# A change to a kernel

A Trainium2 kernel in Tile for eight cores. Each change is traced through the code before it is run; then its result is given, and at the end why.

## The inputs

From the reference program:

~~~python
kernel_name = 'mk_seq_preln_d1_jaxref_r4_d8db09'
~~~

The reference program's inputs, by name, type and shape, before any split over the cores:

~~~text
L0_attn_x: bfloat16 [8, 1024, 512]
L0_attn_W_to_kv: bfloat16 [128, 512]
L0_attn_W_compress: bfloat16 [64, 128]
L0_attn_ln_gamma: bfloat16 [64]
L0_attn_ln_beta: bfloat16 [64]
L0_attn_W_q_comp: bfloat16 [64, 64]
L0_attn_W_kv_comp: bfloat16 [128, 64]
L0_attn_W_comp2lat: bfloat16 [128, 64]
L0_attn_W_out_res: bfloat16 [512, 128]
L0_attn_b_out_res: bfloat16 [512]
L0_ffn_W1: bfloat16 [2048, 512]
L0_ffn_W2: bfloat16 [512, 2048]
L0_ffn_W3: bfloat16 [2048, 512]
~~~

## The kernel

This version passes the check below.

~~~python
import math
import ml_dtypes
import numpy as np
import concourse.bass as bass
from concourse import mybir
BF = mybir.dt.bfloat16
F32 = mybir.dt.float32
ALU = mybir.AluOpType
ACTF = mybir.ActivationFunctionType
AX = mybir.AxisListType
T, D, H, C = 1024, 512, 2048, 64
NT = T // 128
CHUNKS = [(0, 512), (512, 512)]
def input_shard_spec():
    eight = ("core_a", "core_b", "hbm")
    return {
        "L0_attn_x": (eight, None, None),
        "L0_ffn_W1": (eight, None),
        "L0_ffn_W3": (eight, None),
        "L0_ffn_W2": (eight, None),
    }
def _hadamard(n):
    h = np.ones((1, 1), np.float32)
    while h.shape[0] < n:
        h = np.block([[h, h], [h, -h]])
    return h
def _consts():
    ident = np.eye(128, dtype=np.float32)
    t = np.arange(128)
    mask = np.where(t[None, :] <= t[:, None], 0.0, -1e30).astype(np.float32)
    had = _hadamard(128)
    dsum = np.concatenate([np.eye(64), np.eye(64)], 0).astype(np.float32)
    rot = np.zeros((64, 64), np.float32)
    for f in range(32):
        rot[f + 32, f] = -1.0
        rot[f, f + 32] = 1.0
    pk = np.zeros((128, 128), np.float32)
    pk[:64] = np.concatenate([np.eye(64), rot], 1)
    pq = pk / 8.0
    c = np.concatenate([ident, mask, had, dsum, pk, pq], 1)
    inv = 1.0 / 10000.0 ** (np.arange(0, C, 2, dtype=np.float32) / C)
    fr = np.arange(T, dtype=np.float32)[:, None] * inv[None, :].astype(np.float32)
    cos = np.concatenate([np.cos(fr), np.cos(fr)], 1).T
    sin = np.concatenate([np.sin(fr), np.sin(fr)], 1).T
    tab = np.concatenate([cos, sin], 0)
    return c.astype(ml_dtypes.bfloat16), tab.astype(ml_dtypes.bfloat16)
def kernel(tc, ins, outs):
    nc = tc.nc
    x = ins["L0_attn_x"]
    out = outs[0]
    V, S, G, PE = nc.vector, nc.scalar, nc.gpsimd, nc.tensor
    c_np, tab_np = _consts()
    c_d = nc.inline_tensor(c_np, name="kconsts")
    tab_d = nc.inline_tensor(tab_np, name="kropetab")
    from contextlib import ExitStack
    es = ExitStack()
    with es:
        cst = es.enter_context(tc.sbuf_pool(name="cst", bufs=1))
        wk = es.enter_context(tc.sbuf_pool(name="wk", bufs=2))
        mmp = es.enter_context(tc.psum_pool(name="mmp", bufs=4))
        sp = es.enter_context(tc.psum_pool(name="sp", bufs=1))
        trp = es.enter_context(tc.psum_pool(name="trp", bufs=2))
        W1g = cst.tile([128, 8, 4, 256], BF, name="W1g")
        W3g = cst.tile([128, 8, 4, 256], BF, name="W3g")
        W2g = cst.tile([128, 8, 16, 64], BF, name="W2g")
        ev = [cst.tile([128, 8, 512], BF, name=f"ev{i}") for i in range(NT)]
        cc = es.enter_context(
            tc.collective(
                replica_groups=[list(range(8))],
                shared_outs=[W1g[:], W3g[:], W2g[:]] + [e[:] for e in ev],
                sems=3 + NT,
            )
        )
        cs = cst.tile([128, c_np.shape[1]], BF, name="cs")
        nc.sync.dma_start(out=cs[:], in_=c_d[:, :])
        ident, mask, had = cs[:, 0:128], cs[:, 128:256], cs[:, 256:384]
        dsum = cs[:, 384:448]
        pk, pq = cs[0:64, 448:576], cs[0:64, 576:704]
        xt = [cst.tile([128, 512], BF, name=f"x{i}") for i in range(NT)]
        for i in range(4):
            nc.sync.dma_start(out=xt[i][:], in_=x[0, i * 128:(i + 1) * 128, :])
        wtk = cst.tile([128, 512], BF, name="wtk")
        nc.scalar.dma_start(out=wtk[:], in_=ins["L0_attn_W_to_kv"][:, :])
        wcp = cst.tile([64, 128], BF, name="wcp")
        nc.scalar.dma_start(out=wcp[:], in_=ins["L0_attn_W_compress"][:, :])
        w13 = []
        for nm in ("L0_ffn_W1", "L0_ffn_W3"):
            w = cst.tile([128, 2, 512], BF, name=nm)
            nc.scalar.dma_start(out=w[:], in_=ins[nm].rearrange("(a p) d -> p a d", p=128))
            w13.append(w)
        wq = cst.tile([64, 64], BF, name="wq")
        nc.scalar.dma_start(out=wq[:], in_=ins["L0_attn_W_q_comp"][:, :])
        wkv = cst.tile([64, 2, 64], BF, name="wkv")
        nc.scalar.dma_start(
            out=wkv[:], in_=ins["L0_attn_W_kv_comp"].rearrange("(a p) c -> p a c", p=64)
        )
        gam = cst.tile([64, 1], BF, name="gam")
        nc.scalar.dma_start(out=gam[:], in_=ins["L0_attn_ln_gamma"].rearrange("(p o) -> p o", o=1))
        GB = cst.tile([64, 65], BF, name="GB")
        nc.scalar.dma_start(
            out=GB[:, 64:65], in_=ins["L0_attn_ln_beta"].rearrange("(p o) -> p o", o=1)
        )
        tab = cst.tile([128, T], BF, name="tab")
        nc.scalar.dma_start(out=tab[:], in_=tab_d[:, :])
        for i in range(4, 8):
            nc.sync.dma_start(out=xt[i][:], in_=x[0, i * 128:(i + 1) * 128, :])
        w2 = cst.tile([64, 2048], BF, name="w2", tag="hC")
        nc.sync.dma_start(out=w2[:], in_=ins["L0_ffn_W2"][:, :])
        wo = cst.tile([128, 4, 128], BF, name="wo")
        nc.sync.dma_start(
            out=wo[:], in_=ins["L0_attn_W_out_res"].rearrange("(a p) l -> p a l", p=128)
        )
        wcl = cst.tile([128, 64], BF, name="wcl")
        nc.sync.dma_start(out=wcl[:], in_=ins["L0_attn_W_comp2lat"][:, :])
        Gaug = cst.tile([65, 512], BF, name="Gaug")
        nc.sync.dma_start(
            out=Gaug[64:65, :], in_=ins["L0_attn_b_out_res"].rearrange("(o d) -> o d", o=1)
        )
        pw = cst.tile([128, 8], F32, name="pw")
        G.memset(pw[:], -0.5)
        wm = cst.tile([128, 6], F32, name="wm")
        V.bn_stats(out=wm[:], in_=wtk[:])
        wmv = cst.tile([128, 2], F32, name="wmv")
        V.bn_aggr(out=wmv[:], in_=wm[:])
        wtc = cst.tile([128, 512], BF, name="wtc")
        V.tensor_scalar(out=wtc[:], in0=wtk[:], scalar1=wmv[:, 0:1], scalar2=None, op0=ALU.subtract)
        wcT = trp.tile([128, 64], BF, name="wcT", tag="tr")
        PE.transpose(wcT[:], wcp[:], cs[0:64, 0:64])
        wcs = cst.tile([128, 64], F32, name="wcs")
        wcsum = cst.tile([128, 1], F32, name="wcsum")
        S.activation(out=wcs[:], in_=wcT[:], func=ACTF.Copy, accum_out=wcsum[:])
        wcmean = cst.tile([128, 1], F32, name="wcmean")
        V.tensor_scalar(out=wcmean[:], in0=wcsum[:], scalar1=1.0 / 64, scalar2=None, op0=ALU.mult)
        wcc = cst.tile([128, 64], BF, name="wcc")
        V.tensor_scalar(out=wcc[:], in0=wcs[:], scalar1=wcmean[:], scalar2=None, op0=ALU.subtract)
        AT = cst.tile([128, 4, 65], BF, name="AT")
        G.memset(AT[:], 1.0)
        aps = mmp.tile([128, 4, 64], F32, name="aps", tag="mm")
        for k in range(4):
            PE.matmul(aps[:, k, :], lhsT=wtc[:, k * 128:(k + 1) * 128], rhs=wcc[:], start=True, stop=True)
        V.tensor_copy(out=AT[:, :, 0:64], in_=aps[:])
        xT = [wk.tile([128, 4, 128], BF, name=f"xT{i}", tag="xT") for i in range(NT)]
        sq = cst.tile([128, NT], F32, name="sq")
        chT = [cst.tile([65, 512], BF, name=f"chT{h}") for h in range(2)]
        qr = [cst.tile([64, 512], BF, name=f"qr{h}") for h in range(2)]
        kr = cst.tile([64, T], BF, name="kr")
        va = cst.tile([128, NT, 65], BF, name="va")
        def front(h):
            c0 = mmp.tile([128, 4, 65], F32, name="c0", tag="mm")
            for a in range(4):
                i = 4 * h + a
                tp = trp.tile([128, 4, 128], BF, name="tp", tag="tr")
                for k in range(4):
                    PE.transpose(tp[:, k, :], xt[i][:, k * 128:(k + 1) * 128], ident)
                V.tensor_copy(out=xT[i][:], in_=tp[:])
                junk = wk.tile([128, 512], BF, name="junk", bufs=1)
                S.activation(out=junk[:], in_=xt[i][:], func=ACTF.Square, accum_out=sq[:, i:i + 1])
                for k in range(4):
                    PE.matmul(c0[:, a, :], lhsT=xT[i][:, k, :], rhs=AT[:, k, :], start=(k == 0), stop=(k == 3))
            c0s = wk.tile([128, 4, 65], F32, name="c0s")
            V.tensor_copy(out=c0s[:], in_=c0[:])
            cq = wk.tile([128, 4, 64], F32, name="cq")
            V.tensor_tensor(out=cq[:], in0=c0s[:, :, 0:64], in1=c0s[:, :, 0:64], op=ALU.mult)
            v0 = wk.tile([128, 4], F32, name="v0")
            V.tensor_reduce(out=v0[:], in_=cq[:], axis=AX.X, op=ALU.add)
            mn = wk.tile([128, 4], F32, name="mn")
            G.tensor_scalar(out=mn[:], in0=c0s[:, :, 64], scalar1=1.0 / 512, scalar2=None, op0=ALU.mult)
            m2 = wk.tile([128, 4], F32, name="m2")
            G.tensor_tensor(out=m2[:], in0=mn[:], in1=mn[:], op=ALU.mult)
            vx = wk.tile([128, 4], F32, name="vx")
            G.tensor_scalar(out=vx[:], in0=sq[:, 4 * h:4 * h + 4], scalar1=1.0 / 512, scalar2=1e-5, op0=ALU.mult, op1=ALU.add)
            vd = wk.tile([128, 4], F32, name="vd")
            G.tensor_tensor(out=vd[:], in0=vx[:], in1=m2[:], op=ALU.subtract)
            ve = wk.tile([128, 4], F32, name="ve")
            G.tensor_scalar(out=ve[:], in0=vd[:], scalar1=1e-5, scalar2=None, op0=ALU.mult)
            vt = wk.tile([128, 4], F32, name="vt")
            V.scalar_tensor_tensor(out=vt[:], in0=v0[:], scalar=1.0 / 64, in1=ve[:], op0=ALU.mult, op1=ALU.add)
            rr = wk.tile([128, 4], F32, name="rr")
            G.tensor_tensor(out=rr[:], in0=vt[:], in1=pw[:, 0:4], op=ALU.pow)
            chn = wk.tile([128, 4, 65], BF, name="chn")
            G.memset(chn[:, :, 64:65], 1.0)
            for a in range(4):
                V.tensor_scalar(out=chn[:, a, 0:64], in0=c0s[:, a, 0:64], scalar1=rr[:, a:a + 1], scalar2=None, op0=ALU.mult)
            ct = trp.tile([65, 512], BF, name="ct", tag="tr")
            for a in range(4):
                PE.transpose(ct[:, a * 128:(a + 1) * 128], chn[:, a, :], ident)
            S.copy(out=chT[h][:], in_=ct[:])
            for nm, off, dst in (("q", 0, qr[h][:]), ("k", 128, kr[:, h * 512:(h + 1) * 512])):
                ps = mmp.tile([128, 512], F32, name=nm + "ps", tag="mm")
                PE.matmul(ps[:], lhsT=Waug[:, off:off + 128], rhs=chT[h][:], start=True, stop=True)
                sb = wk.tile([128, 512], BF, name=nm + "sb")
                V.tensor_tensor(out=sb[:], in0=ps[:], in1=tab[:, h * 512:(h + 1) * 512], op=ALU.mult)
                p2 = mmp.tile([64, 512], F32, name=nm + "p2", tag="mm")
                PE.matmul(p2[:], lhsT=dsum, rhs=sb[:], start=True, stop=True)
                S.copy(out=dst, in_=p2[:])
            vp = mmp.tile([128, 4, 65], F32, name="vp", tag="mm")
            for a in range(4):
                PE.matmul(vp[:, a, :], lhsT=chT[h][:, a * 128:(a + 1) * 128], rhs=Waug[:, 256:321], start=True, stop=True)
            S.copy(out=va[:, 4 * h:4 * h + 4, :], in_=vp[:])
        Waug = cst.tile([65, 321], BF, name="Waug")
        G.memset(Waug[:, 320:321], 0.0)
        G.memset(Waug[64:65, 320:321], 1.0)
        gamf = cst.tile([64, 1], F32, name="gamf")
        G.tensor_copy(out=gamf[:], in_=gam[:])
        V.tensor_scalar(out=GB[:, 0:64], in0=cs[0:64, 0:64], scalar1=gamf[:], scalar2=None, op0=ALU.mult)
        wtp = mmp.tile([64, 320], F32, name="wtp", tag="mm")
        PE.matmul(wtp[:, 0:128], lhsT=wq[:], rhs=pq, start=True, stop=True)
        PE.matmul(wtp[:, 128:256], lhsT=wkv[:, 0, :], rhs=pk, start=True, stop=True)
        PE.matmul(wtp[:, 256:320], lhsT=wkv[:, 1, :], rhs=cs[0:64, 0:64], start=True, stop=True)
        wts = cst.tile([64, 320], BF, name="wts")
        S.copy(out=wts[:], in_=wtp[:])
        wap = mmp.tile([65, 320], F32, name="wap", tag="mm")
        PE.matmul(wap[:], lhsT=GB[:], rhs=wts[:], start=True, stop=True)
        S.copy(out=Waug[:, 0:320], in_=wap[:])
        wTb = cst.tile([128, 2, 4, 256], BF, name="wTb", tag="hD")
        for n, (w, dst) in enumerate(zip(w13, (W1g, W3g))):
            wT = wTb[:, n]
            for a in range(2):
                tp = trp.tile([128, 4, 128], BF, name="tpw", tag="tr")
                for k in range(4):
                    PE.transpose(tp[:, k, :], w[:, a, k * 128:(k + 1) * 128], ident)
                S.copy(out=wT[:, :, a * 128:(a + 1) * 128], in_=tp[:])
            inc = cc.remote_dma_broadcast_einops(dst[:], wT, remote_sem=cc.sems[n], repeat="R p k h -> S p R k h")
            cc.wait_inc(cc.sems[n], inc, acquire=[dst[:]])
        front(0)
        w2T = cst.tile([128, 16, 64], BF, name="w2T")
        for b in range(2):
            tp = trp.tile([128, 8, 64], BF, name="tp2", tag="tr")
            for a in range(8):
                PE.transpose(tp[:, a, :], w2[:, (8 * b + a) * 128:(8 * b + a + 1) * 128], cs[0:64, 0:64])
            S.copy(out=w2T[:, 8 * b:8 * b + 8, :], in_=tp[:])
        bf0 = cst.tile([128, 16, 64], F32, name="bf0", tag="hA")
        bf1 = cst.tile([128, 16, 64], F32, name="bf1", tag="hB")
        for b in range(2):
            hp = mmp.tile([128, 8, 64], F32, name="hp", tag="mm")
            PE.matmul(hp[:], lhsT=had, rhs=w2T[:, 8 * b:8 * b + 8, :], start=True, stop=True)
            S.mul(out=bf0[:, 8 * b:8 * b + 8, :], in_=hp[:], mul=1.0 / math.sqrt(H))
        w2f = cst.tile([128, 16, 64], BF, name="w2f")
        src, dst = bf0, bf1
        for s, st in enumerate((8, 4, 2, 1)):
            if s == 3:
                dst = w2f
            sv = src[:].rearrange("p (a b c) d -> p a b (c d)", b=2, c=st)
            dv = dst[:].rearrange("p (a b c) d -> p a b (c d)", b=2, c=st)
            G.tensor_tensor(out=dv[:, :, 0, :], in0=sv[:, :, 0, :], in1=sv[:, :, 1, :], op=ALU.add)
            G.tensor_tensor(out=dv[:, :, 1, :], in0=sv[:, :, 0, :], in1=sv[:, :, 1, :], op=ALU.subtract)
            src, dst = dst, src
        inc = cc.remote_dma_broadcast_einops(W2g[:], w2f[:], remote_sem=cc.sems[2], repeat="R p k h -> S p R k h")
        cc.wait_inc(cc.sems[2], inc, acquire=[W2g[:]])
        wop = trp.tile([128, 512], BF, name="wop", tag="tr")
        for a in range(4):
            PE.transpose(wop[:, a * 128:(a + 1) * 128], wo[:, a, :], ident)
        woT = cst.tile([128, 512], BF, name="woT")
        S.copy(out=woT[:], in_=wop[:])
        gp = mmp.tile([64, 512], F32, name="gp", tag="mm")
        PE.matmul(gp[:], lhsT=wcl[:], rhs=wtk[:], start=True, stop=False)
        PE.matmul(gp[:], lhsT=wcl[:], rhs=woT[:], start=False, stop=True)
        S.copy(out=Gaug[0:64, :], in_=gp[:])
        x1 = [cst.tile([128, 512], BF, name=f"x1_{i}") for i in range(NT)]
        xnT = [cst.tile([128, 4, 512], BF, name=f"xnT{c}") for c in range(len(CHUNKS))]
        def attn(i):
            n = (i + 1) * 128
            sps = sp.tile([128, 1024], F32, name="sps", tag="sps")
            lhs = qr[i // 4][:, (i % 4) * 128:(i % 4 + 1) * 128]
            for b in range(0, n, 512):
                e = min(b + 512, n)
                last = e == n
                PE.matmul(sps[:, b:e], lhsT=lhs, rhs=kr[:, b:e], start=True, stop=not last)
                if last:
                    PE.matmul(sps[:, n - 128:n], lhsT=ident, rhs=mask, start=False, stop=True)
            nm = wk.tile([128, 1], F32, name="nm")
            V.tensor_reduce(out=nm[:], in_=sps[:, 0:n], axis=AX.X, op=ALU.max, negate=True)
            P = wk.tile([128, 1024], BF, name="P")
            l = wk.tile([128, 1], F32, name="l")
            S.activation(out=P[:, 0:n], in_=sps[:, 0:n], func=ACTF.Exp, bias=nm[:], accum_out=l[:])
            rl = wk.tile([128, 1], F32, name="rl")
            V.reciprocal(out=rl[:], in_=l[:])
            pt = trp.tile([128, 8, 128], BF, name="pt", tag="tr")
            for j in range(i + 1):
                PE.transpose(pt[:, j, :], P[:, j * 128:(j + 1) * 128], ident)
            PT = wk.tile([128, 8, 128], BF, name="PT")
            V.tensor_copy(out=PT[:, 0:i + 1, :], in_=pt[:, 0:i + 1, :])
            op = mmp.tile([65, 128], F32, name="op", tag="mm")
            for j in range(i + 1):
                PE.matmul(op[:], lhsT=va[:, j, :], rhs=PT[:, j, :], start=(j == 0), stop=(j == i))
            oT = wk.tile([65, 128], BF, name="oT")
            S.copy(out=oT[:], in_=op[:])
            gp = mmp.tile([128, 512], F32, name="gpo", tag="mm")
            PE.matmul(gp[:], lhsT=oT[:], rhs=Gaug[:], start=True, stop=True)
            V.scalar_tensor_tensor(out=x1[i][:], in0=gp[:], scalar=rl[:], in1=xt[i][:], op0=ALU.mult, op1=ALU.add)
            st = wk.tile([128, 6], F32, name="st")
            V.bn_stats(out=st[:], in_=x1[i][:])
            mv = wk.tile([128, 2], F32, name="mv")
            V.bn_aggr(out=mv[:], in_=st[:])
            vv = wk.tile([128, 1], F32, name="vv")
            G.tensor_scalar(out=vv[:], in0=mv[:, 1:2], scalar1=1e-5, scalar2=None, op0=ALU.add)
            rs = wk.tile([128, 1], F32, name="rs")
            G.tensor_tensor(out=rs[:], in0=vv[:], in1=pw[:, 0:1], op=ALU.pow)
            xn = wk.tile([128, 512], BF, name="xn")
            V.tensor_scalar(out=xn[:], in0=x1[i][:], scalar1=mv[:, 0:1], scalar2=rs[:], op0=ALU.subtract, op1=ALU.mult)
            tp = trp.tile([128, 4, 128], BF, name="tpx", tag="tr")
            for k in range(4):
                PE.transpose(tp[:, k, :], xn[:, k * 128:(k + 1) * 128], ident)
            S.copy(out=xnT[i // 4][:, :, (i % 4) * 128:(i % 4 + 1) * 128], in_=tp[:])
        for i in range(4):
            attn(i)
        front(1)
        for i in range(4, 8):
            attn(i)
        hidt = [[cst.tile([128, 4, 512], BF, name=f"hid{c}_{h}", tag="h" + "ABCD"[h]) for h in range(4)] for c in range(2)]
        hid = [[hidt[c][h // 4][:, h % 4, :] for h in range(16)] for c in range(2)]
        for c, (t0, tn) in enumerate(CHUNKS):
            for h in range(16):
                gps = mmp.tile([128, 512], F32, name="gps", tag="mm")
                ups = mmp.tile([128, 512], F32, name="ups", tag="mm")
                for W, ps in ((W1g, gps), (W3g, ups)):
                    for k in range(4):
                        PE.matmul(ps[:], lhsT=W[:, h // 2, k, (h % 2) * 128:(h % 2 + 1) * 128], rhs=xnT[c][:, k, :], start=(k == 0), stop=(k == 3))
                sg = wk.tile([128, 512], BF, name="sg")
                S.activation(out=sg[:], in_=gps[:], func=ACTF.Silu)
                V.tensor_tensor(out=hid[c][h], in0=sg[:], in1=ups[:], op=ALU.mult)
            for a in range(tn // 128):
                i = t0 // 128 + a
                ops = mmp.tile([128, 512], F32, name="ops", tag="mm")
                for h in range(16):
                    PE.matmul(ops[:], lhsT=hid[c][h][:, a * 128:(a + 1) * 128], rhs=W2g[:, :, h, :], start=(h == 0), stop=(h == 15))
                y = wk.tile([128, 512], BF, name="y", bufs=3)
                V.tensor_tensor(out=y[:], in0=ops[:], in1=x1[i][:], op=ALU.add)
                inc = cc.remote_dma_broadcast_einops(ev[i][:], y[:], remote_sem=cc.sems[3 + i], repeat="R p f -> S p R f")
                cc.wait_inc(cc.sems[3 + i], inc, acquire=[ev[i][:]])
                nc.sync.dma_start(out=out[:, i * 128:(i + 1) * 128, :].rearrange("r p f -> p r f"), in_=ev[i][:])
~~~

## The check

Each version is built for the chip and then run in the instruction-level simulator with its race detector on. The run must end, and the outputs must be finite and agree with the reference within bounds. A version can fail by a data race, a semaphore race, a deadlock, NaN or inf, wrong values, a read of memory that it has not written, or a refusal by the build. The simulator fills memory that was never written with NaN and refuses most reads of bytes that still belong to an earlier tile. Tile gives a tile its slot at its first write; tiles of one tag take their slots in the order in which the code first writes them, while other ready work may be reordered; a deadlock over slots is found when the kernel is built. The race detector takes semaphore waits and drains, with what follows from them, as order. Queue order serves between TensorE's matmuls and transposes, except in the row-tile case below; on another engine it does not order a compute instruction's write after an earlier compute instruction's read, whatever the distance. It also counts as data races, when nothing orders them, two engines on one PSUM bank and 32-partition quadrant, reads included; two matmuls from different row tiles of one tiling mode into one bank and quadrant; and two Pool instructions in which different Q7 cores both read or both write the same 16 partitions, the cores being counted from each operand's start partition. A wait on an engine's compute instruction covers its earlier compute instructions. Most reads of SBUF or PSUM bytes last written under another tensor's name are refused, padding included.

## Change 1, to the kernel above

~~~diff
--- before.py
+++ after.py
@@ -10,7 +10,9 @@
 AX = mybir.AxisListType
 T, D, H, C = 1024, 512, 2048, 64
 NT = T // 128
-CHUNKS = [(0, 512), (512, 512)]
+CW = 256
+NC = T // CW
+GROUPS = [(0, 1), (2, 3), (4, 5, 6, 7)]
 def input_shard_spec():
     eight = ("core_a", "core_b", "hbm")
     return {
@@ -37,7 +39,7 @@
     pk = np.zeros((128, 128), np.float32)
     pk[:64] = np.concatenate([np.eye(64), rot], 1)
     pq = pk / 8.0
-    c = np.concatenate([ident, mask, had, dsum, pk, pq], 1)
+    c = np.concatenate([ident, pk, pq, dsum, mask, had, -had], 1)
     inv = 1.0 / 10000.0 ** (np.arange(0, C, 2, dtype=np.float32) / C)
     fr = np.arange(T, dtype=np.float32)[:, None] * inv[None, :].astype(np.float32)
     cos = np.concatenate([np.cos(fr), np.cos(fr)], 1).T
@@ -53,279 +55,329 @@
     c_d = nc.inline_tensor(c_np, name="kconsts")
     tab_d = nc.inline_tensor(tab_np, name="kropetab")
     from contextlib import ExitStack
-    es = ExitStack()
-    with es:
+    with ExitStack() as es:
         cst = es.enter_context(tc.sbuf_pool(name="cst", bufs=1))
         wk = es.enter_context(tc.sbuf_pool(name="wk", bufs=2))
-        mmp = es.enter_context(tc.psum_pool(name="mmp", bufs=4))
-        sp = es.enter_context(tc.psum_pool(name="sp", bufs=1))
+        mmp = es.enter_context(tc.psum_pool(name="mmp", bufs=6))
         trp = es.enter_context(tc.psum_pool(name="trp", bufs=2))
-        W1g = cst.tile([128, 8, 4, 256], BF, name="W1g")
-        W3g = cst.tile([128, 8, 4, 256], BF, name="W3g")
+        WP = [cst.tile([128, 8, 2, 4, 128], BF, name=f"WP{b}") for b in range(2)]
         W2g = cst.tile([128, 8, 16, 64], BF, name="W2g")
         ev = [cst.tile([128, 8, 512], BF, name=f"ev{i}") for i in range(NT)]
         cc = es.enter_context(
             tc.collective(
                 replica_groups=[list(range(8))],
-                shared_outs=[W1g[:], W3g[:], W2g[:]] + [e[:] for e in ev],
+                shared_outs=[WP[0][:], WP[1][:], W2g[:]] + [e[:] for e in ev],
                 sems=3 + NT,
             )
         )
+        def mm(shape, name):
+            return mmp.tile(shape, F32, name=name, tag="mm")
+        def tr(shape, name):
+            return trp.tile(shape, BF, name=name, tag="tr")
+        wtk = cst.tile([128, 512], BF, name="wtk")
+        nc.sync.dma_start(out=wtk[:], in_=ins["L0_attn_W_to_kv"][:, :])
         cs = cst.tile([128, c_np.shape[1]], BF, name="cs")
-        nc.sync.dma_start(out=cs[:], in_=c_d[:, :])
-        ident, mask, had = cs[:, 0:128], cs[:, 128:256], cs[:, 256:384]
-        dsum = cs[:, 384:448]
-        pk, pq = cs[0:64, 448:576], cs[0:64, 576:704]
-        xt = [cst.tile([128, 512], BF, name=f"x{i}") for i in range(NT)]
-        for i in range(4):
-            nc.sync.dma_start(out=xt[i][:], in_=x[0, i * 128:(i + 1) * 128, :])
-        wtk = cst.tile([128, 512], BF, name="wtk")
-        nc.scalar.dma_start(out=wtk[:], in_=ins["L0_attn_W_to_kv"][:, :])
+        nc.scalar.dma_start(out=cs[:, 0:448], in_=c_d[:, 0:448])
+        ident, pk, pq, dsum = cs[:, 0:128], cs[0:64, 128:256], cs[0:64, 256:384], cs[:, 384:448]
+        mask, had, nhad = cs[:, 448:576], cs[:, 576:704], cs[:, 704:832]
         wcp = cst.tile([64, 128], BF, name="wcp")
         nc.scalar.dma_start(out=wcp[:], in_=ins["L0_attn_W_compress"][:, :])
-        w13 = []
-        for nm in ("L0_ffn_W1", "L0_ffn_W3"):
-            w = cst.tile([128, 2, 512], BF, name=nm)
-            nc.scalar.dma_start(out=w[:], in_=ins[nm].rearrange("(a p) d -> p a d", p=128))
-            w13.append(w)
+        xb = cst.tile([128, NT, 512], BF, name="xb")
+        xr = x[0].rearrange("(i p) d -> p i d", p=128)
+        xt = [xb[:, i, :] for i in range(NT)]
+        nc.sync.dma_start(out=xb[:, 0:2, :], in_=xr[:, 0:2, :])
+        w13 = cst.tile([128, 2, 2, 512], BF, name="w13", tag="hA")
+        for n, nm in enumerate(("L0_ffn_W1", "L0_ffn_W3")):
+            nc.sync.dma_start(out=w13[:, n], in_=ins[nm].rearrange("(a p) d -> p a d", p=128))
         wq = cst.tile([64, 64], BF, name="wq")
-        nc.scalar.dma_start(out=wq[:], in_=ins["L0_attn_W_q_comp"][:, :])
+        G.dma_start(out=wq[:], in_=ins["L0_attn_W_q_comp"][:, :])
         wkv = cst.tile([64, 2, 64], BF, name="wkv")
-        nc.scalar.dma_start(
-            out=wkv[:], in_=ins["L0_attn_W_kv_comp"].rearrange("(a p) c -> p a c", p=64)
-        )
+        G.dma_start(out=wkv[:], in_=ins["L0_attn_W_kv_comp"].rearrange("(a p) c -> p a c", p=64))
         gam = cst.tile([64, 1], BF, name="gam")
-        nc.scalar.dma_start(out=gam[:], in_=ins["L0_attn_ln_gamma"].rearrange("(p o) -> p o", o=1))
+        G.dma_start(out=gam[:], in_=ins["L0_attn_ln_gamma"].rearrange("(p o) -> p o", o=1))
         GB = cst.tile([64, 65], BF, name="GB")
-        nc.scalar.dma_start(
-            out=GB[:, 64:65], in_=ins["L0_attn_ln_beta"].rearrange("(p o) -> p o", o=1)
-        )
+        G.dma_start(out=GB[:, 64:65], in_=ins["L0_attn_ln_beta"].rearrange("(p o) -> p o", o=1))
+        nc.sync.dma_start(out=xb[:, 2:4, :], in_=xr[:, 2:4, :])
         tab = cst.tile([128, T], BF, name="tab")
-        nc.scalar.dma_start(out=tab[:], in_=tab_d[:, :])
-        for i in range(4, 8):
-            nc.sync.dma_start(out=xt[i][:], in_=x[0, i * 128:(i + 1) * 128, :])
+        nc.sync.dma_start(out=tab[:], in_=tab_d[:, :])
+        nc.sync.dma_start(out=xb[:, 4:8, :], in_=xr[:, 4:8, :])
+        nc.sync.dma_start(out=cs[:, 448:832], in_=c_d[:, 448:832])
         w2 = cst.tile([64, 2048], BF, name="w2", tag="hC")
         nc.sync.dma_start(out=w2[:], in_=ins["L0_ffn_W2"][:, :])
         wo = cst.tile([128, 4, 128], BF, name="wo")
-        nc.sync.dma_start(
-            out=wo[:], in_=ins["L0_attn_W_out_res"].rearrange("(a p) l -> p a l", p=128)
-        )
+        nc.sync.dma_start(out=wo[:], in_=ins["L0_attn_W_out_res"].rearrange("(a p) l -> p a l", p=128))
         wcl = cst.tile([128, 64], BF, name="wcl")
         nc.sync.dma_start(out=wcl[:], in_=ins["L0_attn_W_comp2lat"][:, :])
         Gaug = cst.tile([65, 512], BF, name="Gaug")
-        nc.sync.dma_start(
-            out=Gaug[64:65, :], in_=ins["L0_attn_b_out_res"].rearrange("(o d) -> o d", o=1)
-        )
+        nc.sync.dma_start(out=Gaug[64:65, :], in_=ins["L0_attn_b_out_res"].rearrange("(o d) -> o d", o=1))
         pw = cst.tile([128, 8], F32, name="pw")
         G.memset(pw[:], -0.5)
+        AT = cst.tile([128, 4, 65], BF, name="AT")
+        G.memset(AT[:], 1.0)
+        Waug = cst.tile([65, 321], BF, name="Waug")
+        G.memset(Waug[:, 320:321], 0.0)
+        G.memset(Waug[64:65, 320:321], 1.0)
+        chn = [cst.tile([128, len(g), 65], BF, name=f"chn{gi}") for gi, g in enumerate(GROUPS)]
+        for t in chn:
+            G.memset(t[:, :, 64:65], 1.0)
         wm = cst.tile([128, 6], F32, name="wm")
         V.bn_stats(out=wm[:], in_=wtk[:])
         wmv = cst.tile([128, 2], F32, name="wmv")
         V.bn_aggr(out=wmv[:], in_=wm[:])
         wtc = cst.tile([128, 512], BF, name="wtc")
         V.tensor_scalar(out=wtc[:], in0=wtk[:], scalar1=wmv[:, 0:1], scalar2=None, op0=ALU.subtract)
-        wcT = trp.tile([128, 64], BF, name="wcT", tag="tr")
+        wcT = tr([128, 64], "wcT")
         PE.transpose(wcT[:], wcp[:], cs[0:64, 0:64])
-        wcs = cst.tile([128, 64], F32, name="wcs")
-        wcsum = cst.tile([128, 1], F32, name="wcsum")
-        S.activation(out=wcs[:], in_=wcT[:], func=ACTF.Copy, accum_out=wcsum[:])
-        wcmean = cst.tile([128, 1], F32, name="wcmean")
-        V.tensor_scalar(out=wcmean[:], in0=wcsum[:], scalar1=1.0 / 64, scalar2=None, op0=ALU.mult)
+        wcst = cst.tile([128, 6], F32, name="wcst")
+        V.bn_stats(out=wcst[:], in_=wcT[:])
+        wcmv = cst.tile([128, 2], F32, name="wcmv")
+        V.bn_aggr(out=wcmv[:], in_=wcst[:])
         wcc = cst.tile([128, 64], BF, name="wcc")
-        V.tensor_scalar(out=wcc[:], in0=wcs[:], scalar1=wcmean[:], scalar2=None, op0=ALU.subtract)
-        AT = cst.tile([128, 4, 65], BF, name="AT")
-        G.memset(AT[:], 1.0)
-        aps = mmp.tile([128, 4, 64], F32, name="aps", tag="mm")
+        V.tensor_scalar(out=wcc[:], in0=wcT[:], scalar1=wcmv[:, 0:1], scalar2=None, op0=ALU.subtract)
+        aps = mm([128, 4, 64], "aps")
         for k in range(4):
             PE.matmul(aps[:, k, :], lhsT=wtc[:, k * 128:(k + 1) * 128], rhs=wcc[:], start=True, stop=True)
-        V.tensor_copy(out=AT[:, :, 0:64], in_=aps[:])
-        xT = [wk.tile([128, 4, 128], BF, name=f"xT{i}", tag="xT") for i in range(NT)]
-        sq = cst.tile([128, NT], F32, name="sq")
-        chT = [cst.tile([65, 512], BF, name=f"chT{h}") for h in range(2)]
-        qr = [cst.tile([64, 512], BF, name=f"qr{h}") for h in range(2)]
-        kr = cst.tile([64, T], BF, name="kr")
-        va = cst.tile([128, NT, 65], BF, name="va")
-        def front(h):
-            c0 = mmp.tile([128, 4, 65], F32, name="c0", tag="mm")
-            for a in range(4):
-                i = 4 * h + a
-                tp = trp.tile([128, 4, 128], BF, name="tp", tag="tr")
+        S.copy(out=AT[:, :, 0:64], in_=aps[:])
+        wTb = cst.tile([128, 2, 2, 4, 128], BF, name="wTb", tag="hB")
+        for b in range(2):
+            for n in range(2):
+                tp = tr([128, 4, 128], "tpw")
                 for k in range(4):
-                    PE.transpose(tp[:, k, :], xt[i][:, k * 128:(k + 1) * 128], ident)
-                V.tensor_copy(out=xT[i][:], in_=tp[:])
-                junk = wk.tile([128, 512], BF, name="junk", bufs=1)
-                S.activation(out=junk[:], in_=xt[i][:], func=ACTF.Square, accum_out=sq[:, i:i + 1])
-                for k in range(4):
-                    PE.matmul(c0[:, a, :], lhsT=xT[i][:, k, :], rhs=AT[:, k, :], start=(k == 0), stop=(k == 3))
-            c0s = wk.tile([128, 4, 65], F32, name="c0s")
-            V.tensor_copy(out=c0s[:], in_=c0[:])
-            cq = wk.tile([128, 4, 64], F32, name="cq")
-            V.tensor_tensor(out=cq[:], in0=c0s[:, :, 0:64], in1=c0s[:, :, 0:64], op=ALU.mult)
-            v0 = wk.tile([128, 4], F32, name="v0")
-            V.tensor_reduce(out=v0[:], in_=cq[:], axis=AX.X, op=ALU.add)
-            mn = wk.tile([128, 4], F32, name="mn")
-            G.tensor_scalar(out=mn[:], in0=c0s[:, :, 64], scalar1=1.0 / 512, scalar2=None, op0=ALU.mult)
-            m2 = wk.tile([128, 4], F32, name="m2")
-            G.tensor_tensor(out=m2[:], in0=mn[:], in1=mn[:], op=ALU.mult)
-            vx = wk.tile([128, 4], F32, name="vx")
-            G.tensor_scalar(out=vx[:], in0=sq[:, 4 * h:4 * h + 4], scalar1=1.0 / 512, scalar2=1e-5, op0=ALU.mult, op1=ALU.add)
-            vd = wk.tile([128, 4], F32, name="vd")
-            G.tensor_tensor(out=vd[:], in0=vx[:], in1=m2[:], op=ALU.subtract)
-            ve = wk.tile([128, 4], F32, name="ve")
-            G.tensor_scalar(out=ve[:], in0=vd[:], scalar1=1e-5, scalar2=None, op0=ALU.mult)
-            vt = wk.tile([128, 4], F32, name="vt")
-            V.scalar_tensor_tensor(out=vt[:], in0=v0[:], scalar=1.0 / 64, in1=ve[:], op0=ALU.mult, op1=ALU.add)
-            rr = wk.tile([128, 4], F32, name="rr")
-            G.tensor_tensor(out=rr[:], in0=vt[:], in1=pw[:, 0:4], op=ALU.pow)
-            chn = wk.tile([128, 4, 65], BF, name="chn")
-            G.memset(chn[:, :, 64:65], 1.0)
-            for a in range(4):
-                V.tensor_scalar(out=chn[:, a, 0:64], in0=c0s[:, a, 0:64], scalar1=rr[:, a:a + 1], scalar2=None, op0=ALU.mult)
-            ct = trp.tile([65, 512], BF, name="ct", tag="tr")
-            for a in range(4):
-                PE.transpose(ct[:, a * 128:(a + 1) * 128], chn[:, a, :], ident)
-            S.copy(out=chT[h][:], in_=ct[:])
-            for nm, off, dst in (("q", 0, qr[h][:]), ("k", 128, kr[:, h * 512:(h + 1) * 512])):
-                ps = mmp.tile([128, 512], F32, name=nm + "ps", tag="mm")
-                PE.matmul(ps[:], lhsT=Waug[:, off:off + 128], rhs=chT[h][:], start=True, stop=True)
-                sb = wk.tile([128, 512], BF, name=nm + "sb")
-                V.tensor_tensor(out=sb[:], in0=ps[:], in1=tab[:, h * 512:(h + 1) * 512], op=ALU.mult)
-                p2 = mmp.tile([64, 512], F32, name=nm + "p2", tag="mm")
-                PE.matmul(p2[:], lhsT=dsum, rhs=sb[:], start=True, stop=True)
-                S.copy(out=dst, in_=p2[:])
-            vp = mmp.tile([128, 4, 65], F32, name="vp", tag="mm")
-            for a in range(4):
-                PE.matmul(vp[:, a, :], lhsT=chT[h][:, a * 128:(a + 1) * 128], rhs=Waug[:, 256:321], start=True, stop=True)
-            S.copy(out=va[:, 4 * h:4 * h + 4, :], in_=vp[:])
-        Waug = cst.tile([65, 321], BF, name="Waug")
-        G.memset(Waug[:, 320:321], 0.0)
-        G.memset(Waug[64:65, 320:321], 1.0)
+                    PE.transpose(tp[:, k, :], w13[:, n, b, k * 128:(k + 1) * 128], ident)
+                (S.copy if n else V.tensor_copy)(out=wTb[:, b, n], in_=tp[:])
+            inc = cc.remote_dma_broadcast_einops(
+                WP[b][:], wTb[:, b], remote_sem=cc.sems[b], repeat="R p n k h -> S p R n k h"
+            )
+            cc.wait_inc(cc.sems[b], inc, acquire=[WP[b][:]])
         gamf = cst.tile([64, 1], F32, name="gamf")
-        G.tensor_copy(out=gamf[:], in_=gam[:])
+        G.tensor_scalar(out=gamf[:], in0=gam[:], scalar1=8.0, scalar2=None, op0=ALU.mult)
         V.tensor_scalar(out=GB[:, 0:64], in0=cs[0:64, 0:64], scalar1=gamf[:], scalar2=None, op0=ALU.mult)
-        wtp = mmp.tile([64, 320], F32, name="wtp", tag="mm")
+        wtp = mm([64, 320], "wtp")
         PE.matmul(wtp[:, 0:128], lhsT=wq[:], rhs=pq, start=True, stop=True)
         PE.matmul(wtp[:, 128:256], lhsT=wkv[:, 0, :], rhs=pk, start=True, stop=True)
         PE.matmul(wtp[:, 256:320], lhsT=wkv[:, 1, :], rhs=cs[0:64, 0:64], start=True, stop=True)
         wts = cst.tile([64, 320], BF, name="wts")
         S.copy(out=wts[:], in_=wtp[:])
-        wap = mmp.tile([65, 320], F32, name="wap", tag="mm")
+        wap = mm([65, 320], "wap")
         PE.matmul(wap[:], lhsT=GB[:], rhs=wts[:], start=True, stop=True)
         S.copy(out=Waug[:, 0:320], in_=wap[:])
-        wTb = cst.tile([128, 2, 4, 256], BF, name="wTb", tag="hD")
-        for n, (w, dst) in enumerate(zip(w13, (W1g, W3g))):
-            wT = wTb[:, n]
-            for a in range(2):
-                tp = trp.tile([128, 4, 128], BF, name="tpw", tag="tr")
+        sq = cst.tile([128, NT], F32, name="sq")
+        qr = [cst.tile([64, 128 * len(g)], BF, name=f"qr{gi}") for gi, g in enumerate(GROUPS)]
+        kr = cst.tile([64, T], BF, name="kr")
+        va = cst.tile([128, NT, 65], BF, name="va")
+        def front(gi):
+            g = GROUPS[gi]
+            n = len(g)
+            i0 = g[0]
+            w = n * 128
+            tsl = slice(i0 * 128, i0 * 128 + w)
+            c0 = mm([128, n, 65], "c0")
+            for a, i in enumerate(g):
+                tp = tr([128, 4, 128], "tp")
                 for k in range(4):
-                    PE.transpose(tp[:, k, :], w[:, a, k * 128:(k + 1) * 128], ident)
-                S.copy(out=wT[:, :, a * 128:(a + 1) * 128], in_=tp[:])
-            inc = cc.remote_dma_broadcast_einops(dst[:], wT, remote_sem=cc.sems[n], repeat="R p k h -> S p R k h")
-            cc.wait_inc(cc.sems[n], inc, acquire=[dst[:]])
-        front(0)
-        w2T = cst.tile([128, 16, 64], BF, name="w2T")
-        for b in range(2):
-            tp = trp.tile([128, 8, 64], BF, name="tp2", tag="tr")
-            for a in range(8):
-                PE.transpose(tp[:, a, :], w2[:, (8 * b + a) * 128:(8 * b + a + 1) * 128], cs[0:64, 0:64])
-            S.copy(out=w2T[:, 8 * b:8 * b + 8, :], in_=tp[:])
-        bf0 = cst.tile([128, 16, 64], F32, name="bf0", tag="hA")
-        bf1 = cst.tile([128, 16, 64], F32, name="bf1", tag="hB")
-        for b in range(2):
-            hp = mmp.tile([128, 8, 64], F32, name="hp", tag="mm")
-            PE.matmul(hp[:], lhsT=had, rhs=w2T[:, 8 * b:8 * b + 8, :], start=True, stop=True)
-            S.mul(out=bf0[:, 8 * b:8 * b + 8, :], in_=hp[:], mul=1.0 / math.sqrt(H))
-        w2f = cst.tile([128, 16, 64], BF, name="w2f")
-        src, dst = bf0, bf1
-        for s, st in enumerate((8, 4, 2, 1)):
-            if s == 3:
-                dst = w2f
-            sv = src[:].rearrange("p (a b c) d -> p a b (c d)", b=2, c=st)
-            dv = dst[:].rearrange("p (a b c) d -> p a b (c d)", b=2, c=st)
-            G.tensor_tensor(out=dv[:, :, 0, :], in0=sv[:, :, 0, :], in1=sv[:, :, 1, :], op=ALU.add)
-            G.tensor_tensor(out=dv[:, :, 1, :], in0=sv[:, :, 0, :], in1=sv[:, :, 1, :], op=ALU.subtract)
-            src, dst = dst, src
-        inc = cc.remote_dma_broadcast_einops(W2g[:], w2f[:], remote_sem=cc.sems[2], repeat="R p k h -> S p R k h")
-        cc.wait_inc(cc.sems[2], inc, acquire=[W2g[:]])
-        wop = trp.tile([128, 512], BF, name="wop", tag="tr")
-        for a in range(4):
-            PE.transpose(wop[:, a * 128:(a + 1) * 128], wo[:, a, :], ident)
-        woT = cst.tile([128, 512], BF, name="woT")
-        S.copy(out=woT[:], in_=wop[:])
-        gp = mmp.tile([64, 512], F32, name="gp", tag="mm")
-        PE.matmul(gp[:], lhsT=wcl[:], rhs=wtk[:], start=True, stop=False)
-        PE.matmul(gp[:], lhsT=wcl[:], rhs=woT[:], start=False, stop=True)
-        S.copy(out=Gaug[0:64, :], in_=gp[:])
+                    PE.transpose(tp[:, k, :], xt[i][:, k * 128:(k + 1) * 128], ident)
+                xT = wk.tile([128, 4, 128], BF, name="xT")
+                V.tensor_copy(out=xT[:], in_=tp[:])
+                junk = wk.tile([128, 512], BF, name="junk", bufs=1)
+                S.activation(out=junk[:], in_=xt[i], func=ACTF.Square, accum_out=sq[:, i:i + 1])
+                for k in range(4):
+                    PE.matmul(c0[:, a, :], lhsT=xT[:, k, :], rhs=AT[:, k, :], start=(k == 0), stop=(k == 3))
+            cq = wk.tile([128, n, 64], F32, name=f"cq{n}")
+            c0s = wk.tile([128, n, 65], F32, name=f"c0s{n}")
+            V.tensor_copy(out=c0s[:], in_=c0[:])
+            V.tensor_tensor(out=cq[:], in0=c0s[:, :, 0:64], in1=c0s[:, :, 0:64], op=ALU.mult)
+            v0 = wk.tile([128, n], F32, name=f"v0{n}")
+            V.tensor_reduce(out=v0[:], in_=cq[:], axis=AX.X, op=ALU.add)
+            nm2 = wk.tile([128, n], F32, name=f"nm2{n}")
+            V.scalar_tensor_tensor(out=nm2[:], in0=c0s[:, :, 64], scalar=-1.0 / (512.0 * 512.0), in1=c0s[:, :, 64], op0=ALU.mult, op1=ALU.mult)
+            vd = wk.tile([128, n], F32, name=f"vd{n}")
+            V.scalar_tensor_tensor(out=vd[:], in0=sq[:, i0:i0 + n], scalar=1.0 / 512, in1=nm2[:], op0=ALU.mult, op1=ALU.add)
+            ve = wk.tile([128, n], F32, name=f"ve{n}")
+            V.tensor_scalar(out=ve[:], in0=vd[:], scalar1=64e-5, scalar2=64e-10, op0=ALU.mult, op1=ALU.add)
+            vt = wk.tile([128, n], F32, name=f"vt{n}")
+            V.tensor_tensor(out=vt[:], in0=ve[:], in1=v0[:], op=ALU.add)
+            rr = wk.tile([128, n], F32, name=f"rr{n}")
+            G.tensor_tensor(out=rr[:], in0=vt[:], in1=pw[:, 0:n], op=ALU.pow)
+            V.tensor_tensor(out=chn[gi][:, :, 0:64], in0=c0s[:, :, 0:64], in1=rr[:].unsqueeze(2).broadcast_to([128, n, 64]), op=ALU.mult)
+            ct = tr([65, w], "ct")
+            for a in range(n):
+                PE.transpose(ct[:, a * 128:(a + 1) * 128], chn[gi][:, a, :], ident)
+            chT = wk.tile([65, w], BF, name=f"chT{n}", bufs=1)
+            V.tensor_copy(out=chT[:], in_=ct[:])
+            for nm, off, dst in (("q", 0, qr[gi][:]), ("k", 128, kr[:, tsl])):
+                ps = mm([128, w], nm + "ps")
+                PE.matmul(ps[:], lhsT=Waug[:, off:off + 128], rhs=chT[:], start=True, stop=True)
+                sb = wk.tile([128, w], BF, name=nm + f"sb{n}", bufs=1)
+                V.tensor_tensor(out=sb[:], in0=ps[:], in1=tab[:, tsl], op=ALU.mult)
+                p2 = mm([64, w], nm + "p2")
+                PE.matmul(p2[:], lhsT=dsum, rhs=sb[:], start=True, stop=True)
+                S.copy(out=dst, in_=p2[:])
+            vp = mm([128, n, 65], "vp")
+            for a in range(n):
+                PE.matmul(vp[:, a, :], lhsT=chT[:, a * 128:(a + 1) * 128], rhs=Waug[:, 256:321], start=True, stop=True)
+            S.copy(out=va[:, i0:i0 + n, :], in_=vp[:])
+        P = [cst.tile([128, (i + 1) * 128], BF, name=f"P{i}") for i in range(NT)]
+        rl = [cst.tile([128, 1], F32, name=f"rl{i}") for i in range(NT)]
+        last_exp = [None]
+        def scores(i):
+            n = (i + 1) * 128
+            gi = [k for k, g in enumerate(GROUPS) if i in g][0]
+            a = i - GROUPS[gi][0]
+            lhs = qr[gi][:, a * 128:(a + 1) * 128]
+            blocks = [(b, min(b + 512, n)) for b in range(0, n, 512)]
+            nb = len(blocks)
+            nm = wk.tile([128, 2], F32, name="nm")
+            sps = []
+            for bi, (b, e) in enumerate(blocks):
+                ps = mm([128, 512], "sps")
+                sps.append(ps)
+                last = e == n
+                PE.matmul(ps[:, 0:e - b], lhsT=lhs, rhs=kr[:, b:e], start=True, stop=not last)
+                if last:
+                    PE.matmul(ps[:, e - b - 128:e - b], lhsT=ident, rhs=mask, start=False, stop=True)
+                V.tensor_reduce(out=nm[:, bi:bi + 1], in_=ps[:, 0:e - b], axis=AX.X, op=ALU.max, negate=True)
+            l = wk.tile([128, 2], F32, name="l")
+            m = nm[:, 0:1]
+            if nb == 2:
+                mt = wk.tile([128, 1], F32, name="mt")
+                V.tensor_tensor(out=mt[:], in0=nm[:, 0:1], in1=nm[:, 1:2], op=ALU.min)
+                m = mt[:]
+            for bi, (b, e) in enumerate(blocks):
+                last_exp[0] = S.activation(out=P[i][:, b:e], in_=sps[bi][:, 0:e - b], func=ACTF.Exp, bias=m, accum_out=l[:, bi:bi + 1])
+            if nb == 2:
+                ls = wk.tile([128, 1], F32, name="ls")
+                V.tensor_tensor(out=ls[:], in0=l[:, 0:1], in1=l[:, 1:2], op=ALU.add)
+                V.reciprocal(out=rl[i][:], in_=ls[:])
+            else:
+                V.reciprocal(out=rl[i][:], in_=l[:, 0:1])
         x1 = [cst.tile([128, 512], BF, name=f"x1_{i}") for i in range(NT)]
-        xnT = [cst.tile([128, 4, 512], BF, name=f"xnT{c}") for c in range(len(CHUNKS))]
-        def attn(i):
-            n = (i + 1) * 128
-            sps = sp.tile([128, 1024], F32, name="sps", tag="sps")
-            lhs = qr[i // 4][:, (i % 4) * 128:(i % 4 + 1) * 128]
-            for b in range(0, n, 512):
-                e = min(b + 512, n)
-                last = e == n
-                PE.matmul(sps[:, b:e], lhsT=lhs, rhs=kr[:, b:e], start=True, stop=not last)
-                if last:
-                    PE.matmul(sps[:, n - 128:n], lhsT=ident, rhs=mask, start=False, stop=True)
-            nm = wk.tile([128, 1], F32, name="nm")
-            V.tensor_reduce(out=nm[:], in_=sps[:, 0:n], axis=AX.X, op=ALU.max, negate=True)
-            P = wk.tile([128, 1024], BF, name="P")
-            l = wk.tile([128, 1], F32, name="l")
-            S.activation(out=P[:, 0:n], in_=sps[:, 0:n], func=ACTF.Exp, bias=nm[:], accum_out=l[:])
-            rl = wk.tile([128, 1], F32, name="rl")
-            V.reciprocal(out=rl[:], in_=l[:])
-            pt = trp.tile([128, 8, 128], BF, name="pt", tag="tr")
+        xnT = [cst.tile([128, 4, CW], BF, name=f"xnT{c}") for c in range(NC)]
+        def attend(i):
+            pt = tr([128, i + 1, 128], "pt")
             for j in range(i + 1):
-                PE.transpose(pt[:, j, :], P[:, j * 128:(j + 1) * 128], ident)
+                PE.transpose(pt[:, j, :], P[i][:, j * 128:(j + 1) * 128], ident)
             PT = wk.tile([128, 8, 128], BF, name="PT")
-            V.tensor_copy(out=PT[:, 0:i + 1, :], in_=pt[:, 0:i + 1, :])
-            op = mmp.tile([65, 128], F32, name="op", tag="mm")
+            V.tensor_copy(out=PT[:, 0:i + 1, :], in_=pt[:])
+            op = mm([65, 128], "op")
             for j in range(i + 1):
                 PE.matmul(op[:], lhsT=va[:, j, :], rhs=PT[:, j, :], start=(j == 0), stop=(j == i))
             oT = wk.tile([65, 128], BF, name="oT")
             S.copy(out=oT[:], in_=op[:])
-            gp = mmp.tile([128, 512], F32, name="gpo", tag="mm")
+            gp = mm([128, 512], "gpo")
             PE.matmul(gp[:], lhsT=oT[:], rhs=Gaug[:], start=True, stop=True)
-            V.scalar_tensor_tensor(out=x1[i][:], in0=gp[:], scalar=rl[:], in1=xt[i][:], op0=ALU.mult, op1=ALU.add)
+            V.scalar_tensor_tensor(out=x1[i][:], in0=gp[:], scalar=rl[i][:], in1=xt[i], op0=ALU.mult, op1=ALU.add)
             st = wk.tile([128, 6], F32, name="st")
             V.bn_stats(out=st[:], in_=x1[i][:])
             mv = wk.tile([128, 2], F32, name="mv")
             V.bn_aggr(out=mv[:], in_=st[:])
             vv = wk.tile([128, 1], F32, name="vv")
-            G.tensor_scalar(out=vv[:], in0=mv[:, 1:2], scalar1=1e-5, scalar2=None, op0=ALU.add)
+            V.tensor_scalar(out=vv[:], in0=mv[:, 1:2], scalar1=1e-5, scalar2=None, op0=ALU.add)
             rs = wk.tile([128, 1], F32, name="rs")
             G.tensor_tensor(out=rs[:], in0=vv[:], in1=pw[:, 0:1], op=ALU.pow)
             xn = wk.tile([128, 512], BF, name="xn")
             V.tensor_scalar(out=xn[:], in0=x1[i][:], scalar1=mv[:, 0:1], scalar2=rs[:], op0=ALU.subtract, op1=ALU.mult)
-            tp = trp.tile([128, 4, 128], BF, name="tpx", tag="tr")
+            tp = tr([128, 4, 128], "tpx")
             for k in range(4):
                 PE.transpose(tp[:, k, :], xn[:, k * 128:(k + 1) * 128], ident)
-            S.copy(out=xnT[i // 4][:, :, (i % 4) * 128:(i % 4 + 1) * 128], in_=tp[:])
-        for i in range(4):
-            attn(i)
-        front(1)
-        for i in range(4, 8):
-            attn(i)
-        hidt = [[cst.tile([128, 4, 512], BF, name=f"hid{c}_{h}", tag="h" + "ABCD"[h]) for h in range(4)] for c in range(2)]
-        hid = [[hidt[c][h // 4][:, h % 4, :] for h in range(16)] for c in range(2)]
-        for c, (t0, tn) in enumerate(CHUNKS):
-            for h in range(16):
-                gps = mmp.tile([128, 512], F32, name="gps", tag="mm")
-                ups = mmp.tile([128, 512], F32, name="ups", tag="mm")
-                for W, ps in ((W1g, gps), (W3g, ups)):
+            S.copy(out=xnT[i // 2][:, :, (i % 2) * 128:(i % 2 + 1) * 128], in_=tp[:])
+        def gprep():
+            wop = tr([128, 512], "wop")
+            for a in range(4):
+                PE.transpose(wop[:, a * 128:(a + 1) * 128], wo[:, a, :], ident)
+            woT = cst.tile([128, 512], BF, name="woT")
+            S.copy(out=woT[:], in_=wop[:])
+            gp = mm([64, 512], "gp")
+            PE.matmul(gp[:], lhsT=wcl[:], rhs=wtk[:], start=True, stop=False)
+            PE.matmul(gp[:], lhsT=wcl[:], rhs=woT[:], start=False, stop=True)
+            S.copy(out=Gaug[0:64, :], in_=gp[:])
+        def w2prep():
+            w2T = cst.tile([128, 16, 64], BF, name="w2T")
+            for b in range(2):
+                tp = tr([128, 8, 64], "tp2")
+                for a in range(8):
+                    PE.transpose(tp[:, a, :], w2[:, (8 * b + a) * 128:(8 * b + a + 1) * 128], cs[0:64, 0:64])
+                S.copy(out=w2T[:, 8 * b:8 * b + 8, :], in_=tp[:])
+            bf0 = cst.tile([128, 16, 64], F32, name="bf0", tag="hD")
+            bf1 = cst.tile([128, 16, 64], F32, name="bf1", tag="hC")
+            w2f = cst.tile([128, 16, 64], BF, name="w2f")
+            for q in range(2):
+                hp = mm([128, 2, 4, 64], "hp")
+                for o in range(2):
+                    oq = 2 * q + o
+                    for a in range(4):
+                        sgn = bin(oq & a).count("1") % 2
+                        PE.matmul(hp[:, o], lhsT=nhad if sgn else had, rhs=w2T[:, 4 * a:4 * a + 4, :], start=(a == 0), stop=(a == 3))
+                S.mul(out=bf0[:, 8 * q:8 * q + 8, :], in_=hp[:].rearrange("p o a d -> p (o a) d"), mul=1.0 / math.sqrt(H))
+            src = bf0
+            for s, st in enumerate((2, 1)):
+                dst = w2f if s else bf1
+                sv = src[:].rearrange("p (a b c) d -> p a b (c d)", b=2, c=st)
+                dv = dst[:].rearrange("p (a b c) d -> p a b (c d)", b=2, c=st)
+                G.tensor_tensor(out=dv[:, :, 0, :], in0=sv[:, :, 0, :], in1=sv[:, :, 1, :], op=ALU.add)
+                G.tensor_tensor(out=dv[:, :, 1, :], in0=sv[:, :, 0, :], in1=sv[:, :, 1, :], op=ALU.subtract)
+                src = dst
+            inc = cc.remote_dma_broadcast_einops(W2g[:], w2f[:], remote_sem=cc.sems[2], repeat="R p k h -> S p R k h")
+            cc.wait_inc(cc.sems[2], inc, acquire=[W2g[:]])
+        hid = [cst.tile([128, 16, CW], BF, name=f"hid{c}", tag=f"hid{c % 2}") for c in range(NC)]
+        HORD = [2 * r for r in range(8)] + [2 * r + 1 for r in range(8)]
+        first_silu = [True]
+        def ffn1(c, hs):
+            for h in hs:
+                r, b = h // 2, h % 2
+                gu = mm([128, 2, CW], "gu")
+                for n in range(2):
                     for k in range(4):
-                        PE.matmul(ps[:], lhsT=W[:, h // 2, k, (h % 2) * 128:(h % 2 + 1) * 128], rhs=xnT[c][:, k, :], start=(k == 0), stop=(k == 3))
-                sg = wk.tile([128, 512], BF, name="sg")
-                S.activation(out=sg[:], in_=gps[:], func=ACTF.Silu)
-                V.tensor_tensor(out=hid[c][h], in0=sg[:], in1=ups[:], op=ALU.mult)
-            for a in range(tn // 128):
-                i = t0 // 128 + a
-                ops = mmp.tile([128, 512], F32, name="ops", tag="mm")
-                for h in range(16):
-                    PE.matmul(ops[:], lhsT=hid[c][h][:, a * 128:(a + 1) * 128], rhs=W2g[:, :, h, :], start=(h == 0), stop=(h == 15))
+                        PE.matmul(gu[:, n, :], lhsT=WP[b][:, r, n, k, :], rhs=xnT[c][:, k, :], start=(k == 0), stop=(k == 3))
+                sg = wk.tile([128, CW], BF, name="sg", bufs=3)
+                si = S.activation(out=sg[:], in_=gu[:, 0, :], func=ACTF.Silu)
+                if first_silu[0]:
+                    first_silu[0] = False
+                    tc.add_manual_dep(
+                        si.ins, last_exp[0].ins.name,
+                        mybir.DependencyInfo(mybir.DependencyClass.NoSync, mybir.DependencyReason.DATA),
+                        reason="act table order",
+                    )
+                V.tensor_tensor(out=hid[c][:, h, :], in0=sg[:], in1=gu[:, 1, :], op=ALU.mult)
+        def ffn2(c):
+            for a in range(CW // 128):
+                i = c * (CW // 128) + a
+                ops = mm([128, 512], "ops")
+                for n, h in enumerate(HORD):
+                    PE.matmul(ops[:], lhsT=hid[c][:, h, a * 128:(a + 1) * 128], rhs=W2g[:, :, h, :], start=(n == 0), stop=(n == 15))
                 y = wk.tile([128, 512], BF, name="y", bufs=3)
                 V.tensor_tensor(out=y[:], in0=ops[:], in1=x1[i][:], op=ALU.add)
                 inc = cc.remote_dma_broadcast_einops(ev[i][:], y[:], remote_sem=cc.sems[3 + i], repeat="R p f -> S p R f")
                 cc.wait_inc(cc.sems[3 + i], inc, acquire=[ev[i][:]])
                 nc.sync.dma_start(out=out[:, i * 128:(i + 1) * 128, :].rearrange("r p f -> p r f"), in_=ev[i][:])
+        front(0)
+        scores(0)
+        scores(1)
+        gprep()
+        attend(0)
+        attend(1)
+        front(1)
+        scores(2)
+        scores(3)
+        w2prep()
+        front(2)
+        for i in range(4, 8):
+            scores(i)
+        ffn1(0, HORD[0:2])
+        attend(2)
+        ffn1(0, HORD[2:5])
+        attend(3)
+        ffn1(0, HORD[5:8])
+        attend(4)
+        ffn1(0, HORD[8:11])
+        attend(5)
+        ffn1(0, HORD[11:16])
+        ffn2(0)
+        ffn1(1, HORD[0:3])
+        attend(6)
+        ffn1(1, HORD[3:6])
+        attend(7)
+        ffn1(1, HORD[6:16])
+        for c in range(1, NC):
+            ffn2(c)
+            if c + 1 < NC:
+                ffn1(c + 1, HORD)
~~~

### Trace

1. The hunks in order:
   - Header: `CHUNKS` gives way to `CW = 256`, `NC = 4` and `GROUPS`.
   - Constants: the columns of `c` are reordered and `-had` is added, so `cs` is [128, 832].
   - PSUM: `mmp` goes to 6 buffers and `sp` is removed; `trp` stays at 2.
   - Gathered weights: `W1g`/`W3g` become `WP[0..1]`.
   - Loads: x goes into one `xb`, `w13` becomes one tile on tag hA, and four small loads move to `G`.
   - Compress weights: `bn_stats` reads `wcT` in PSUM, and `wTb` moves to tag hB.
   - `front`: three groups, with a factor 8 moved into `gamf`.
   - Attention: split into `scores` and `attend`, with persistent `P{i}` and `rl{i}`.
   - `w2prep`: two Hadamard stages move into matmuls, with `bf0` on hD and `bf1` on hC.
   - FFN: four column chunks, and `hid` goes to tags hid0/hid1. A manual dependency is added and the order is interleaved.

2. Constants. The column starts are ident 0, pk 128, pq 256, dsum 384, mask 448, had 576 and nhad 704, ending at 832. These match the slices. The two DMAs write 0:448 and 448:832, and every column used lies in one of them. No byte is left unwritten.

3. PSUM. 6 + 2 = 8 banks. The largest mm tile is 512 fp32 = 2048 bytes, and the largest tr tile, `pt` at i=7, is 8*128*2 = 2048 bytes. Each tile fits one bank. In `gu`, `hp` and `c0` several groups share a bank. Does a later `first_mm` spoil an earlier group? The Trainium skill on PSUM says it clears bits and not data. Each group here is finished (k=3 or a=3) before the next starts, so the sums stand.

4. Weight layout. The old read was `W[:, h // 2, k, (h % 2) * 128:...]`. The new one is `WP[b][:, r, n, k, :]` with r=h//2 and b=h%2. `wTb[:, b, n]` comes from `w13[:, n, b, ...]`, where b is the 128-row half. For h=0, 7 and 15 these give (r,b) = (0,0), (3,1) and (7,1), the same rows as before. Semaphores 0 and 1 each still carry one broadcast of 1024 elements per partition, and each wait acquires the tile that was written.

5. Layer norm scaling. The new `vt` is v0 + 64e-5*(var) + 64e-10, which is 64 times the old v0/64 + 1e-5*(var+1e-5). So `rr` is an eighth of the old value, and `gamf` times 8 restores it. The bias in `GB[:, 64:65]` multiplies the ones column of `chn` and stays unscaled, as it should. `pow` reads `pw[:, 0:n]` with n at most 4, within its 8 columns.

6. Hadamard. `hp[:, o]` sums over a=0..3 with the sign from popcount(oq & a), which equals stages 8 and 4. The copy puts oq=2q+o at rows 4*oq..4*oq+3 of `bf0`. Stages 2 and 1 follow through `bf1` into `w2f`, and each stage writes all 16 rows. `bf1` takes the slot of `w2`, whose last readers, the transposes, come earlier in the code. No slot cycle follows.

7. `hid` slots. hid2 needs the release of hid0. Its readers are in `ffn2(0)`, written before `ffn1(2)`; hid3 likewise follows `ffn2(1)`. `ffn1(0)` reads `xnT[0]`, complete after `attend(1)`; `ffn1(1)` comes after `attend(3)`. Orders close. The manual dependency points from the first Silu to `last_exp`, set by `scores(7)`, which is traced before it, so it closes no cycle.

8. SBUF space. `hid` used to share tags hA to hD with the staging tiles; now hid0 and hid1 are separate while hA to hD still exist. `P` was 2*2048 bytes and is now one tile per i. Does the total fit? First the passing kernel, per partition, small tiles rounded to 32 bytes.
   - Collective tiles: 32768+16384+65536 = 114688.
   - Other `cst` tiles: cs 1408, x 8192, wtk 1024, wcp 256, W1/W3 4096, wq to GB 576, tab 2048, hA to hD 16384, wo/wcl/Gaug 2176, pw/wm/wmv 96, wtc 1024, wcs to wcc 448, AT 544, sq 32, chT/qr/kr 6144, va 1056, Waug/gamf/wts 1344, w2T/w2f 4096, woT 1024, x1 8192, xnT 8192. These come to 68352, making 183040.
   - `wk`: front tiles and q/k buffers 12864; nm, l, rl 192; P and PT 8192; oT 512; st to rs 256; xn 2048; sg 2048; y 3072. Sum 29184.
   - Total 212224.

   The Trainium skill on SBUF gives about 208 KiB usable after the 16 KiB descriptor scratch, which is 212992 bytes. The passing kernel fits with only 768 bytes left.

9. The same sum after the change.
   - Collective tiles are 114688 again.
   - cs 1664, xb 8192, wtk 1024, wcp 256, wq to GB 576, tab 2048, wo/wcl/Gaug 2176, pw 32, AT 544, Waug 672, chn 1120, wm to wcc 1280, gamf/wts/sq 704, qr 2048, kr 2048, va 1056: 25440, making 140128.
   - hA to hD, 4 times 4096: 16384, making 156512.
   - P, 36*256 = 9216, and rl 256: 165984.
   - x1 8192, xnT 4*2048, woT 1024, w2T and w2f 4096: 187488.
   - hid, 2 tags of 16*256*2 = 8192: 16384, making 203872.
   - `wk`: xT 2048, junk 1024, cq 3072, c0s 3200, small statistics 768, chT 1536, q/k sb 3072, nm/l/mt/ls 256, PT 4096, oT 512, st to rs 256, xn 2048, sg 1536, y 3072. Sum 26496.
   - Total 230368.

   This is 17376 bytes over 212992. It is also 992 over the full 229376 active bytes, though that smaller margin depends on rounding. Could sharing save it? Pools reserve their slots per tag, and all these pools are open together in one `ExitStack`; only hC has two tiles, already counted once. The space does not suffice.

10. Remaining places. `scores` writes `P[i]` in full for its n columns, and `attend` reads only those. `rl[i]` is written before `attend(i)` reads it. GpSimd operands are all in SBUF. The bf16 reads of `wcT` by the Vector engine are legal PSUM reads. No other fault stands out.

11. Weighing. The dataflow traced above holds, but the SBUF demand rises by about 18 KB over a kernel with under 1 KB to spare, chiefly from separate `hid` tags and persistent `P`. The allocation does not depend on a schedule and is met at build, before any run. The remaining doubt is the exact usable size. Forecast: the build refuses for lack of SBUF space.

Verdict before the run: the build refuses it (chance of passing: 10 in 100).

### Result

The version was refused by the build.

~~~text
ValueError: Not enough space for pool "wk" with 25.875 kb per partition, max_allocated=0 in MemoryType.SB. There was 8.75 kb per partition left
Pool allocated at kernel.py:75
~~~

## Trying a fix

Step 9 found this fault: its 26496 bytes for `wk` are the message's 25.875 kb, against 8.75 kb left, so 17536 bytes must go. Splitting `hid` over tags hA to hD frees 16384; the short-lived `w2T`, put on hA after `w13`, frees the remaining 2048.

~~~diff
--- before.py
+++ after.py
@@ -292,5 +292,5 @@
             S.copy(out=Gaug[0:64, :], in_=gp[:])
         def w2prep():
-            w2T = cst.tile([128, 16, 64], BF, name="w2T")
+            w2T = cst.tile([128, 16, 64], BF, name="w2T", tag="hA")
             for b in range(2):
                 tp = tr([128, 8, 64], "tp2")
@@ -319,5 +319,5 @@
             inc = cc.remote_dma_broadcast_einops(W2g[:], w2f[:], remote_sem=cc.sems[2], repeat="R p k h -> S p R k h")
             cc.wait_inc(cc.sems[2], inc, acquire=[W2g[:]])
-        hid = [cst.tile([128, 16, CW], BF, name=f"hid{c}", tag=f"hid{c % 2}") for c in range(NC)]
+        hid = [[cst.tile([128, 8, CW], BF, name=f"hid{c}_{s}", tag="h" + "ABCD"[2 * (c % 2) + s]) for s in range(2)] for c in range(NC)]
         HORD = [2 * r for r in range(8)] + [2 * r + 1 for r in range(8)]
         first_silu = [True]
@@ -338,5 +338,5 @@
                         reason="act table order",
                     )
-                V.tensor_tensor(out=hid[c][:, h, :], in0=sg[:], in1=gu[:, 1, :], op=ALU.mult)
+                V.tensor_tensor(out=hid[c][h // 8][:, h % 8, :], in0=sg[:], in1=gu[:, 1, :], op=ALU.mult)
         def ffn2(c):
             for a in range(CW // 128):
@@ -344,5 +344,5 @@
                 ops = mm([128, 512], "ops")
                 for n, h in enumerate(HORD):
-                    PE.matmul(ops[:], lhsT=hid[c][:, h, a * 128:(a + 1) * 128], rhs=W2g[:, :, h, :], start=(n == 0), stop=(n == 15))
+                    PE.matmul(ops[:], lhsT=hid[c][h // 8][:, h % 8, a * 128:(a + 1) * 128], rhs=W2g[:, :, h, :], start=(n == 0), stop=(n == 15))
                 y = wk.tile([128, 512], BF, name="y", bufs=3)
                 V.tensor_tensor(out=y[:], in0=ops[:], in1=x1[i][:], op=ALU.add)
~~~

The patch frees 18432 bytes, leaving 896 after `wk`. Slot sharing brings a deadlock risk, but the chains follow the code: `w13`, `w2T`, `hid0_0`, `hid2_0` on hA; `wTb`, `hid0_1`, `hid2_1` on hB; `w2`, `bf1`, `hid1_0`, `hid3_0` on hC; `bf0`, `hid1_1`, `hid3_1` on hD. Each last reader precedes the next first write. The simulator has not yet run this version, so a hidden race or value fault remains possible; passing is likelier than not. Chance of passing: 80 in 100.

The patched version passed the check.

The run confirms that the patched version fits and keeps to the check's rules; it was not run on a chip. The patch cures the shortage and keeps the change. It gives up possible overlap: `hid0_0` waits for the `hp` matmuls that read `w2T`, and `w2T` for the transposes of `w13`. The sentence before the patch, that `w2T` "frees the remaining 2048", is false: after 16384, 1152 bytes remained to be freed, and `w2T` frees 2048.

## Why change 1 failed

All pools are open together in one `ExitStack`, so each must fit in what the earlier ones leave, as the message applies it. Each tag keeps its largest tile times its buffers for the whole kernel. Before the change `hid` reused hA to hD, which the staging tiles hold anyway, and `P` rotated through two buffers; that kept the passing kernel within the limit.

On a chip. The build refuses this version, so no program exists and nothing reaches a chip.

The trace in hindsight. The forecast was right, and step 9 decided it. Its "17376 bytes over 212992" is right as a subtraction, but 212992 is not the limit in effect. With `cst` at 203872 and 8960 bytes left, the capacity is 212832, 160 below the skill's approximate 208 KiB, and the shortage is 17536. In step 8 "front tiles and q/k buffers 12864" should be 12928, so `wk` is 29248 and the passing total 212288; "only 768 bytes left" is then 544. In step 9 "only hC has two tiles" overlooks the tags hid0 and hid1, which hold two tiles each; the sum counts them once, as it should. The verdict does not depend on these. The result settles the doubt over usable size. The runtime claims of steps 2 to 7 and 10 were not run on the failing version; the patched version passed with the lines of steps 2 to 6 unchanged except for the tag of `w2T`, and with new slots for `hid`, the subject of step 7.

To carry over. When a change moves a large tile off shared tags, or makes a rotating buffer persistent, in a kernel whose SBUF is nearly full, add up every tag of all pools open together, times its buffers, before looking at the dataflow.
